# Transformer layer on image patch tokens with attention for selected tokens

A Trainium2 kernel in raw Bass, and a series of changes to it. Each change is traced through the code, then its result is given.

The kernel works on 64 images in 16 groups of `GB` = 4, and each engine runs `body` for 21 periods, all but the sync queue walking a list of `stage:step:lag` entries so that several groups are in flight at once. The sync queue loads image tiles, the vector and GpSimd engines sum them into patches, the tensor engine does every projection, transpose and feed-forward matmul in the PSUM banks `psA`, `psC`, `psF`, `psO` and `psS`, and the scalar engine applies Gelu and exponentials and copies banks out. Before the periods a setup phase folds the weights together; the first two groups have their patch sums spread by `spread_sums` on the tensor engine and reduced by `add_spread` on the vector engine. Counting semaphores order everything: a producer increments its stage's count, and a consumer waits for a number, mostly the one that `at(group, name)` gives. The tensor engine reuses a bank only behind a wait for the count of the engine that read it.

## The inputs

The reference program's inputs, by name, type and shape:

~~~text
x: float32 [64, 12, 224, 224]
L0_tok_channel_weights: float32 [12, 192]
L0_attn_Wqkv_w: float32 [192, 576]
L0_attn_Wqkv_b: float32 [576]
L0_attn_sel_w: float32 [192, 2]
L0_attn_sel_b: float32 [2]
L0_attn_out_w: float32 [192, 192]
L0_attn_out_b: float32 [192]
L0_attn_temperature: float32 [1]
L0_ffn_in_weight: float32 [768, 192]
L0_ffn_in_bias: float32 [768]
L0_ffn_out_weight: float32 [768, 192]
~~~

## The kernel

This version passes the check below. Parts that the changes do not touch are left out, as marked.

~~~python
import numpy as np
import concourse.bass as bass
from concourse import mybir
from contextlib import ExitStack
B, C, IMG, PATCH, D, HEADS, HID = 64, 12, 224, 16, 192, 12, 768
N = IMG // PATCH
T = N * N
HD = D // HEADS
KSEL = int(np.ceil(np.sqrt(T)))
GB = 4
NG = B // GB
BC = GB * C
SLOTS = GB * KSEL
HALF = T // 2
GT = GB * T
Z1 = BC
ZR = 64
PR = ZR
FR = PR + BC
AUX = 3
PF = BC + 1
TMC = 2 * BC + GB * AUX
FC = PR + TMC
W1 = C + 1
PAIRS = 8
WPART_OF = [0, 1, 2, 0, 1, 2, 0, 1]
SK = PAIRS * W1
DH = D // 2
HP = HEADS // 2
ROWS = 2 * SLOTS
ODD = 64
KM = ZR + SLOTS
PROWS = ODD + SLOTS
HT = HID // 128
HA = 4
FT = 7
FP = T // FT
OT = GB * FP
QR = 4
QB = QR * IMG
NQ = GB * C * IMG // QR // 128
TQ = 3
XT = NQ // TQ
NT = NG * XT
ADDED = (3,)
HALVED = (0, 5)
EARLY = (0,)
END = NG + 5
MM = HT + 1
NF1 = 2 * HT
EPS = 1e-5
NEG = -10000.0
COLS = {}
# ... lines 54 to 59 left out
NCOLS = _at
def constants():
    k = np.zeros((128, NCOLS), np.float32)
    def col(name):
        a, b = COLS[name]
        return k[:, a:b]
# ... lines 66 to 89 left out
    def __init__(self, sem, names):
        self.sem, self.names = sem, names.split()
    def at(self, group, name):
        return group * len(self.names) + (self.names.index(name) + 1)
def program(nc, x, cw, wqkv, bqkv, selw, selb, ow, ob, temp, w1t, b1, w2, consts, e48, e13r, out):
    f32, bf16, i32 = mybir.dt.float32, mybir.dt.bfloat16, mybir.dt.int32
    ALU, ACT, AX = mybir.AluOpType, mybir.ActivationFunctionType, mybir.AxisListType
# ... lines 97 to 99 left out
    scratch = nc.dram_tensor("patch_sums", (NG, 128, NQ * N), f32, kind="Internal").ap()
    sums_in = scratch.rearrange("g p q -> g (p q)").rearrange("g (r q) -> g r q", r=BC)
    with ExitStack() as ctx:
        def sb(name, shape, dt=f32):
            return ctx.enter_context(nc.sbuf_tensor(name, shape, dt))
        def ps(name):
            return ctx.enter_context(nc.psum_tensor(name, [128, 512], f32))
        def sem(name):
            return ctx.enter_context(nc.semaphore(name))
        K = sb("K", [128, NCOLS])
        def kc(name, rows=128):
            a, b = COLS[name]
            return K[0:rows, a:b]
# ... lines 113 to 119 left out
        OB = sb("OB", [ZR, D])
# ... lines 121 to 123 left out
        TMR = sb("TMR", [PF, TMC])
# ... lines 125 to 128 left out
        X = [sb(f"X{k}", [128, TQ * QB // (2 if k in ADDED else 1)]) for k in range(XT)]
        R = sb("R", [128, 2, NQ * N])
        Praw = sb("Praw", [BC, 2, NQ * 128 * N // BC])
        Pt = sb("Pt", [BC, 2, T])
        P = [sb(f"P{i}", [PF, T]) for i in range(2)]
        FM = [sb(f"FM{i}", [KM, T]) for i in range(2)]
# ... lines 135 to 138 left out
        TS = sb("TS", [HALF, 2, 1 + GB])
# ... lines 140 to 144 left out
        F = [sb(f"F{i}", [HALF, 2, FC]) for i in range(2)]
        v26, d1, d2 = (sb(n, [HALF, 4 * GB, W1]) for n in ("v26", "d1", "d2"))
        SP = sb("SP", [HALF, 4 * GB, PAIRS, W1], bf16)
# ... lines 148 to 150 left out
        ZY = sb("ZY", [FR, SLOTS])
        UB = sb("UB", [KM, HP, 2, SLOTS])
        Sm = sb("Sm", [ROWS, HP, T])
        mx, nm, rsum, rinv = (sb(n, [ROWS, HP]) for n in ("mx", "nm", "rsum", "rinv"))
        ET = sb("ET", [HALF, 2 * HP, ROWS])
# ... lines 156 to 162 left out
        XH = sb("XH", [DH + 1, 2, ROWS])
        actS = sb("actS", [128, HT, 2 * ODD])
        OS = [sb(f"OS{i}", [SLOTS, D]) for i in range(2)]
# ... lines 166 to 179 left out
        psS = ctx.enter_context(nc.psum_tensor("psS", [128, 3, 512], f32))
# ... lines 181 to 226 left out
        def periods(body):
            for p in range(END):
                body(0, p)
        def by_itself(engine):
            engine.sem_inc(passed, 1)
        def active(g):
            return not isinstance(g, int) or 0 <= g < NG
        def exists(g):
            return not isinstance(g, int) or g >= 0
        def follows(g):
            return not isinstance(g, int) or g < NG
        def landed(group, par):
            return (group - par) * 8 + 16
        def tile_in(g, k):
            return xg[bass.ds(g, 1), :, k * TQ * QB:(k + 1) * TQ * QB]
        def half_rows(g, k, h):
            return tile_in(g, k).rearrange("o p (q r w) -> (o p) q r w", q=TQ, r=2)[:, :, h, :]
        def half_tile(k):
            return X[k][:, :].rearrange("p (q w) -> p q w", q=TQ)
        def spread_in(g):
            return (psC, psS[:, 2]) if g else psO
        def pieces():
            half = HALF * 4
            for bank in range(2):
                for a in range(3):
                    at = 0
                    while at < half:
                        k, off = divmod((2 * a + bank) * half + at, NQ * N)
                        n = min(NQ * N - off, half - at)
                        yield bank, a, k, off, at, n, (a, at) == (0, 0), (a, at + n) == (2, half)
                        at += n
        def pair_of(i, k, lag):
            return 2 * i + (k - int(lag)) // 2
        def features(u):
            f = F[u % 2]
            return (f[:, :, PR:FR].rearrange("p k (b c) -> p k b c", b=GB),
                    f[:, :, FR + BC:FC].rearrange("p k (b c) -> p k b c", b=GB))
        def kb(t):
            return t.rearrange("p (k b) -> p k b", k=2)
        def by_c(t):
            return kb(t).unsqueeze(3).broadcast_to([HALF, 2, GB, C])
        def loaded(g):
            return (g + 1) * 16
        def by_tile(t):
            return t[:, :].rearrange("p (i m) -> p i m", i=FT)
        def tokens_by_tile(ap):
            return ap.rearrange("p (m i) -> p i m", i=FT)
# ... lines 274 to 305 left out
        def _(sp):
            def first_weights(t):
                if t == 2:
                    sp.dma_start(W1T[0:DH, :, :], w1t.rearrange("(k d) n -> d k n", k=2)).then_inc(w_ffn, 16)
                elif t == 4:
                    sp.dma_start(Wqkv[0:DH, :, :], wqkv.rearrange("(k d) n -> d k n", k=2)).then_inc(w_att, 16)
                    sp.dma_start(Wo[:, :, :], ow.rearrange("(h d) e -> d h e", h=HEADS)).then_inc(w_att, 16)
                elif t == 6:
                    sp.dma_start(OB[:, :], ob.to_broadcast([ZR, D])).then_inc(w_ob, 16)
            def body(i, k):
                g = 4 * i + k - 1
                for t in (3, 0, 1, 2, 4, 5, 6) if isinstance(g, int) and g == 0 else range(XT):
                    if active(g + 1):
                        if exists(g) and not (isinstance(g, int) and g == 0 and t in ADDED):
                            sp.wait_ge(dve_L, XT * g + t + 1)
                        if t in ADDED and not exists(g):
                            sp.dma_start(X3, tile_in(g + 1, t).rearrange("o p q -> (o p) q")).then_inc(x_whole, 16)
                        elif t in ADDED:
                            sp.dma_start(half_tile(t), half_rows(g + 1, t, 0)).then_inc(x_in[t], 16)
                        else:
                            sp.dma_start(X[t][:, :], tile_in(g + 1, t).rearrange("o p q -> (o p) q")).then_inc(x_in[t], 16)
                    if not exists(g):
                        first_weights(t)
                    elif isinstance(g, int) and g == 0 and t == 1:
                        sp.dma_start(W2[:, :, :], w2.rearrange("(h p) e -> p h e", h=HT)).then_inc(w_out, 16)
            sp.dma_start(K[:, :], consts).then_inc(w_cw, 16)
            periods(body)
            for r in range(2):
                sp.wait_ge(sums_out[r], landed(NG - 4 + r, r))
                sp.wait_ge(y_out[r], landed(NG - 2 + r, r))
                sp.wait_ge(scat[r], landed(NG - 2 + r, r))
        @block.gpsimd
        def _(pool):
            def add_halves(g, t):
                pool.wait_ge(x_in[t], loaded(g - 1))
                by_itself(pool)
                pool.dma_start(half_tile(t), half_rows(g, t, 1), accum_op=ALU.add).then_inc(x_added[t], 16)
            def halve(g, t, done):
                pool.wait_ge(x_in[t], loaded(g))
                v = X[t][:, :].rearrange("p (q r w) -> p q r w", q=TQ, r=QR)
                pool.tensor_tensor(v[:, :, 0:2, :], v[:, :, 0:2, :], v[:, :, 2:4, :], ALU.add).then_inc(done[t], 1)
            def sum_quarters(g, r):
# ... lines 348 to 354 left out
                pool.wait_ge(pool_P.sem, pool_P.at(g - 2, "q23"))
                pool.wait_ge(pe_A.sem, pe_A.at(g - 2, "tm"))
                pool.tensor_tensor(P[r][0:BC, :], Pt[:, 0, :], Pt[:, 1, :], ALU.add).then_inc(pool_P.sem, 1)
            def store_chosen(g, k, e, q):
                pool.wait_ge(dve_C.sem, dve_C.at(q, f"os{e}"))
                pool.wait_ge(y_out[e], landed(g, e))
                by_itself(pool)
                pool.indirect_dma_start(orows, bass.IndirectOffsetOnAxis(ap=idx[k][:, 0:1], axis=0), OS[e][:, :], None
                                        ).then_inc(scat[e], 16)
# ... lines 364 to 379 left out
            def body(i, k):
                for what in plan:
                    stage, step, lag = what.split(":")
                    g, u = 4 * i + k - int(lag), (k - int(lag)) % 4
                    if not active(g) or (isinstance(g, int) and (g == 0 or g == 1 and stage in "PXH")):
                        continue
                    if stage == "X":
                        add_halves(g, int(step))
                    elif stage == "H":
                        halve(g, int(step), x_halved)
                    elif stage == "P":
                        sum_quarters(g, u % 2)
                    elif stage == "K":
                        stage_K(g, u, step)
                    elif stage == "A":
                        second_variance(pool, g)
                    elif u % 2:
                        for e in range(2):
                            store_chosen(g - 1 + e, u - 1 + e, e, pair_of(i, k, lag))
            for t in EARLY:
                halve(0, t, early)
            add_halves(1, 3)
            halve(1, 0, x_halved)
            for part in ("v", "d1", "d2"):
                stage_K(0, 0, part)
            halve(1, 5, x_halved)
            periods(body)
        @block.tensor
        def _(pe):
            def bias_first(k):
                return slice(0, DH + 1) if k == 0 else slice(0, DH)
            def weights():
                pe.wait_ge(w_cw, NW_CW * 16)
                pe.wait_ge(dve_W.sem, dve_W.at(0, "rp"))
                pe.matmul(psC[0:SK, 0:D], copies[:, 0:SK], cw0[:, :], start=True, stop=True)
                mm = pe.matmul(psA[0:FR, 0:D], copies[:, SK:SK + FR], cw0[:, :], start=True, stop=True)
                mm.then_inc(pe_W.sem, 1)
                pe.wait_ge(dve_W.sem, dve_W.at(0, "bw1"))
                for k in range(2):
                    mm = pe.transpose(psC[0:DH, k * SK:k * SK + SK], WcS[:, k * DH:k * DH + DH], kc("ident")[0:SK, 0:SK])
                mm.then_inc(pe_W.sem, 1)
                for k in range(2):
                    mm = pe.transpose(psA[0:DH, k * FR:k * FR + FR], WcR[:, k * DH:k * DH + DH], kc("ident")[0:FR, 0:FR])
                mm.then_inc(pe_W.sem, 1)
                pe.wait_ge(dve_W.sem, dve_W.at(0, "ws"))
                for k in range(2):
                    mm = pe.matmul(psO[0][0:BC, 0:BC], WT4[0:DH, k, 0:BC], WT4[0:DH, k, 0:BC], start=(k == 0), stop=(k == 1))
                mm.then_inc(pe_W.sem, 1)
                pe.wait_ge(w_sel, NW_SEL * 16)
                for k in range(2):
                    mm = pe.matmul(psO[1][0:ZR, 0:2], WT4[bias_first(k), k, 0:ZR], Wsel[bias_first(k), k, :],
                                   start=(k == 0), stop=(k == 1))
                mm.then_inc(pe_W.sem, 1)
                pe.wait_ge(w_ffn, NW_FFN * 16)
                for n in range(2):
                    for k in range(2):
                        mm = pe.matmul((psF, psC)[n][0:SK, 0:HID // 2], WST[bias_first(k), k, :],
                                       W1T[bias_first(k), k, n * HID // 2:(n + 1) * HID // 2], start=(k == 0), stop=(k == 1))
                mm.then_inc(pe_W.sem, 1)
                pe.wait_ge(w_att, NW_ATT * 16)
                pe.wait_ge(act_W.sem, act_W.at(0, "m1"))
                banks = [(psS[:, 0], psS[:, 1]), (psS[:, 2], psA[:, :]), (psC[:, :], psF[:, :])]
                for m in range(3):
                    for h in range(HEADS):
                        to = banks[m][h // HP][0:HD, (h % HP) * ZR:(h % HP) * ZR + ZR]
                        for k in range(2):
                            mm = pe.matmul(to, Wqkv[bias_first(k), k, m * D + h * HD:m * D + h * HD + HD],
                                           WT4[bias_first(k), k, 0:ZR], start=(k == 0), stop=(k == 1))
                    mm.then_inc(pe_W.sem, 1)
                    if m == 1:
                        spread_sums(0)
                        pe.wait_ge(act_W.sem, act_W.at(0, "k"))
                        step_A(0, 0, "tm")
            def spread_sums(g):
                pe.wait_ge(dve_L, XT * g + XT)
                pe.wait_ge(dve_W.sem, dve_W.at(0, "tmb"))
                pe.wait_ge(act_W.sem, act_W.at(0, "ini"))
                for bank, a, k, off, at, n, first, last in pieces():
                    mm = pe.matmul(spread_in(g)[bank][0:BC, at:at + n], pick[:, k, 2 - a:2 - a + BC], R[:, g, off:off + n],
                                   start=first, stop=last)
                mm.then_inc(pe_P, 1)
            def weights_attention():
                pe.wait_ge(act_W.sem, act_W.at(0, "v"))
                for h in range(HEADS):
                    mm = pe.matmul((psO[0] if h < HP else psO[1])[0:ZR, (h % HP) * ZR:(h % HP) * ZR + ZR],
                                   MqT[:, h, :], MkT[:, h, :], start=True, stop=True)
                mm.then_inc(pe_W.sem, 1)
                for h in range(HEADS):
                    j = h % HP
                    r = ZR * (h // HP)
                    mm = pe.matmul(psS[r:r + ZR, j // 2, (j % 2) * D:(j % 2) * D + D], MvT[:, h, :], Wo[:, h, :],
                                   start=True, stop=True)
                mm.then_inc(pe_W.sem, 1)
            def step_A(g, u, name):
                r = u % 2
                if name == "tm":
                    if isinstance(g, int) and g < 2:
                        pe.wait_ge(dve_P, 2 * g + 2)
                    else:
                        pe.wait_ge(pool_P.sem, pool_P.at(g - 2, "p"))
                    if exists(g - 1):
                        pe.wait_ge(dve_A.sem, dve_A.at(g - 1, "S2"))
                    for k in range(2):
                        mm = pe.matmul(psA[0:HALF, k * TMC:(k + 1) * TMC], P[r][:, k * HALF:(k + 1) * HALF], TMR[:, :],
                                       start=True, stop=True)
                elif name == "zt":
                    pe.wait_ge(dve_A.sem, dve_A.at(g, "z"))
                    by_itself(pe)
                    for k in range(2):
                        mm = pe.transpose(psA[0:ZR, k * HALF:(k + 1) * HALF], F[r][:, k, 0:ZR], kc("ident")[0:HALF, 0:HALF])
                elif name == "sl":
                    pe.wait_ge(dve_A.sem, dve_A.at(g, "sel"))
                    pe.wait_ge(act_K.sem, act_K.at(g, "k2"))
                    for k in range(2):
                        mm = pe.transpose(psA[0:GB, k * HALF:(k + 1) * HALF], TS[:, k, 1:1 + GB], kc("ident")[0:HALF, 0:HALF])
                else:
                    pe.wait_ge(dve_A.sem, dve_A.at(g, "sr"))
                    for k in range(2):
                        mm = pe.matmul(psA[0:HALF, 400 + k * GB:400 + (k + 1) * GB], srow[:, k * HALF:(k + 1) * HALF],
                                       kc("ident")[0:GB, 0:GB], start=True, stop=True)
                mm.then_inc(pe_A.sem, 1)
            def step_K(g, u, name):
                k = int(name[2]) - 1
                pe.wait_ge(act_K.sem, act_K.at(g, "k1" if k else "L"))
                if not k:
                    pe.wait_ge(act_A.sem, act_A.at(g, "fm"))
                to = psA[:, :].bitcast(bf16)
                for n in range(2 * GB):
                    c0 = (n % GB) * T + (n // GB) * HALF
                    mm = pe.transpose(to[0:SK, c0:c0 + HALF], SP[:, 2 * n + k, :, :].rearrange("p n c -> p (n c)"),
                                      identb[0:HALF, 0:HALF])
                mm.then_inc(pe_K.sem, 1)
# ... lines 512 to 532 left out
            def step_S(g, u, name):
                r = u % 2
                if name == "sc":
                    pe.wait_ge(act_A.sem, act_A.at(g, "fm"))
                    pe.wait_ge(dve_G.sem, dve_G.at(g, "ub1"))
                    pe.wait_ge(act_G.sem, act_G.at(g, "rs"))
                    for j in range(HP):
                        mm = pe.matmul(psS[0:ROWS, j // 2, (j % 2) * T:(j % 2 + 1) * T],
# ... lines 541 to 555 left out
            def step_at(g, j):
                if j == 0:
                    pe.wait_ge(dve_S.sem, dve_S.at(g, "g1"))
                    if isinstance(g, int) and g < 2:
                        pe.wait_ge(dve_W.sem, dve_W.at(0, "ob"))
                mm = pe.matmul(psS[0:SLOTS, 0, 0:D], G2[:, j, :], B2[:, j, :], start=(j == 0), stop=(j == HP - 1))
                if j == HP - 1:
                    mm.then_inc(pe_S.sem, 1)
            def step_C(q, name):
# ... lines 565 to 570 left out
                elif name in ("fa", "fb"):
                    pe.wait_ge(act_C.sem, act_C.at(q, "XH" if name == "fa" else "ga"))
                    for h in range(HA) if name == "fa" else range(HA, HT):
                        for k in range(2):
# ... lines 575 to 581 left out
            def step_F1(g, u, n):
                if n == 0:
                    pe.wait_ge(act_K.sem, act_K.at(g, "k1"))
                    if isinstance(g, int) and g == 0:
                        pe.wait_ge(dve_W.sem, dve_W.at(0, "alM"))
                if exists(g if n else g - 1):
                    pe.wait_ge(act_F1.sem, act_F1.at(g if n else g - 1, f"n{(n - 1) % NF1}"))
                pe.matmul(psF[:, 0:GT // 2], M1S[:, (n // 2) * 128:(n // 2 + 1) * 128],
                          Stk1[u % 2][:, (n % 2) * (GT // 2):(n % 2 + 1) * (GT // 2)], start=True, stop=True).then_inc(pe_F1.sem, 1)
            def step_F2(g, u, i, m):
                to = psO[(i + u) % 2][0:OT, 0:D]
                if m == 0:
                    if i == 0 and isinstance(g, int) and g == 0:
                        pe.wait_ge(w_out, 16)
                        pe.wait_ge(dve_W.sem, dve_W.at(0, "alR"))
                    if i == 0:
                        pe.wait_ge(act_F1.sem, act_F1.at(g, f"n{NF1 - 1}"))
                    if exists(g if i >= 2 else g - 1):
                        pe.wait_ge(act_F2.sem, act_F2.at(g if i >= 2 else g - 1, f"o{(i - 2) % FT}"))
                if m < HT:
                    pe.matmul(to, act_sb[u % 2][:, m, i * OT:(i + 1) * OT], W2[:, m, :], start=(m == 0), stop=False)
                else:
                    if i == 0:
                        pe.wait_ge(act_K.sem, act_K.at(g, "k2"))
                    pe.matmul(to, Stk2[u % 2][:, i * OT:(i + 1) * OT], RS[:, :], start=False, stop=True).then_inc(pe_F2.sem, 1)
            first = ("K:tr1:1 K:tr2:1 f:0:1 A:sl:1 f:1:1 f:2:1 f:3:1 f:4:1 f:5:1 f:6:1 f:7:1 P:1:0 A:st:1 f:8:1 "
                     "f:9:1 A:tm:0 G:ga:1 f:10:1 f:11:1 o:0.0:1 o:0.1:1 o:0.2:1 G:u:1 o:1.0:1 o:1.1:1 o:1.2:1 "
                     "o:2.0:1 S:sc:1 o:2.1:1 o:2.2:1").split()
            plan = ("A:zt:1 o:1.1:2 o:1.2:2 o:2.0:2 o:2.1:2 S:et:2 o:2.2:2 o:3.0:2 o:3.1:2 S:g:2 o:3.2:2 K:tr1:1 "
                    "o:4.0:2 o:4.1:2 K:tr2:1 f:0:1 at:0:2 A:sl:1 at:1:2 o:4.2:2 f:1:1 at:2:2 f:2:1 o:5.0:2 f:3:1 "
                    "A:st:1 o:5.1:2 f:4:1 G:ga:1 f:5:1 o:5.2:2 f:6:1 G:u:1 f:7:1 o:6.0:2 C:xt:2 f:8:1 o:6.1:2 C:fa:2 "
                    "f:9:1 S:sc:1 f:10:1 o:6.2:2 f:11:1 C:fb:2 A:tm:0 o:0.0:1 o:0.1:1 o:0.2:1 C:f2:2 o:1.0:1").split()
            def body(i, k):
                for what in first if isinstance(i, int) and k == 1 else plan:
                    stage, step, lag = what.split(":")
                    g, u = 4 * i + k - int(lag), (k - int(lag)) % 4
                    if isinstance(g, int) and g == 0 and k == 2 and stage == "o" and step[0] in "12":
                        continue
                    if not active(g) or (step in ("tm", "zt") and isinstance(g, int) and g == 0):
                        continue
                    if stage == "P":
                        spread_sums(g)
                    elif stage == "C":
                        if u % 2:
                            step_C(pair_of(i, k, lag), step)
                    elif stage == "o":
                        for m in {0: (0, 1), 1: (2, 3), 2: (4, 5, 6)}[int(step[2])]:
                            step_F2(g, u, int(step[0]), m)
                    elif stage == "f":
                        step_F1(g, u, int(step))
                    elif stage == "at":
                        step_at(g, 2 * int(step))
                        step_at(g, 2 * int(step) + 1)
                    else:
                        {"A": step_A, "G": step_G, "K": step_K, "S": step_S}[stage](g, u, step)
            weights()
            step_A(0, 0, "zt")
            weights_attention()
            pe.wait_ge(act_W.sem, act_W.at(0, "b2"))
            periods(body)
        @block.scalar
        def _(act):
            def weights():
                act.dma_start(cw0[:, :], cw).then_inc(w_cw, 16)
                act.dma_start(WST[DH:DH + 1, 0, :], e13r).then_inc(w_cw, 16)
                act.dma_start(WT4[DH:DH + 1, 0, :], e48).then_inc(w_cw, 16)
                act.dma_start(Wsel[0:DH, :, :], selw.rearrange("(k d) n -> d k n", k=2)).then_inc(w_sel, 16)
                act.dma_start(Wsel[DH:DH + 1, 0, :], selb).then_inc(w_sel, 16)
                act.dma_start(temp_sb[:, :], temp.to_broadcast([ZR, 1])).then_inc(w_sel, 16)
                act.dma_start(W1T[DH:DH + 1, 0, :], b1).then_inc(w_ffn, 16)
                act.dma_start(Wqkv[DH:DH + 1, 0, :], bqkv).then_inc(w_att, 16)
# ... lines 653 to 664 left out
            def first_group():
                act.wait_ge(pe_W.sem, pe_W.at(0, "m1"))
                for k in range(2):
                    ins = act.activation(M1f[:, k * HID // 2:(k + 1) * HID // 2], (psF, psC)[k][0:SK, 0:HID // 2], ACT.Copy)
                ins.then_inc(act_W.sem, 1)
                banks = [(psS[:, 0], psS[:, 1]), (psS[:, 2], psA[:, :]), (psC[:, :], psF[:, :])]
                for m in range(3):
                    name, to = [("q", MqT), ("k", MkT), ("v", MvT)][m]
                    act.wait_ge(pe_W.sem, pe_W.at(0, name))
                    for k in range(2):
                        ins = act.activation(to[:, k * HP:(k + 1) * HP, :],
                                             banks[m][k][0:HD, 0:HP * ZR].rearrange("p (h c) -> p h c", h=HP), ACT.Copy)
                    ins.then_inc(act_W.sem, 1)
                step_A(0, 0, "fm")
                step_A(0, 0, "e")
                act.activation(warm[:, :], kc("ones", 1)[:, 0:1], ACT.Gelu)
                act.wait_ge(pe_W.sem, pe_W.at(0, "a4"))
                for k in range(2):
                    ins = act.activation(A4[:, k * HP:(k + 1) * HP, :], psO[k][0:ZR, 0:HP * ZR]
                                         .rearrange("p (h c) -> p h c", h=HP), ACT.Copy, scale=float(HD) ** -0.5)
                ins.then_inc(act_W.sem, 1)
                for name in "HML":
                    step_K(0, 0, name)
                act.wait_ge(pe_W.sem, pe_W.at(0, "b2"))
                for k in range(3):
                    ins = act.activation(B2[:, 2 * k:2 * k + 2, :].rearrange("p j e -> p (j e)"), psS[:, k, 0:2 * D], ACT.Copy)
                ins.then_inc(act_W.sem, 1)
            def step_A(g, u, name):
                if name == "e":
                    act.wait_ge(dve_A.sem, dve_A.at(g, "D0"))
                    act.activation(Ex2[:, :, :], Dm[:, :, :], ACT.Exp).then_inc(act_A.sem, 1)
                else:
                    act.wait_ge(pe_A.sem, pe_A.at(g, "zt"))
                    if exists(g - 2):
                        act.wait_ge(pe_S.sem, pe_S.at(g - 2, "sc"))
                    act.activation(FM[u % 2][0:ZR, :], psA[0:ZR, 0:T], ACT.Copy).then_inc(act_A.sem, 1)
            def step_K(g, u, name):
                if name in "HML":
                    act.wait_ge(pool_K.sem, pool_K.at(g, {"H": "w", "M": "d1", "L": "d2"}[name]))
                    if name == "H" and exists(g - 1):
                        act.wait_ge(pe_K.sem, pe_K.at(g - 1, "tr2"))
                    src, n0, n1 = {"H": (v26, 0, 3), "M": (d1, 3, 6), "L": (d2, 6, 8)}[name]
                    act.activation(SP[:, :, n0:n1, :], src[:, :, :].unsqueeze(2).broadcast_to([HALF, 4 * GB, n1 - n0, W1]),
                                   ACT.Copy).then_inc(act_K.sem, 1)
                elif name == "k1":
                    act.wait_ge(pe_K.sem, pe_K.at(g, "tr1"))
                    if exists(g - 2):
                        act.wait_ge(pe_F1.sem, pe_F1.at(g - 2, f"n{NF1 - 1}"))
                    act.activation(by_tile(Stk1[u % 2]), tokens_by_tile(psA[:, :].bitcast(bf16)[0:SK, 0:GT]), ACT.Copy).then_inc(act_K.sem, 1)
                else:
                    act.wait_ge(pe_K.sem, pe_K.at(g, "tr2"))
                    if exists(g - 2):
                        act.wait_ge(pe_F2.sem, pe_F2.at(g - 2, f"o{FT - 1}"))
                    act.activation(by_tile(Stk2[u % 2]), tokens_by_tile(psA[:, :].bitcast(bf16)[0:SK, 0:GT]), ACT.Copy).then_inc(act_K.sem, 1)
            def step_R(g, u, name):
                r = u % 2
# ... lines 721 to 728 left out
            def step_G(g, u, name):
                act.wait_ge(pe_G.sem, pe_G.at(g, "rs"))
                act.activation(res[:, :], psS[0:SLOTS, 0, D:2 * D], ACT.Copy).then_inc(act_G.sem, 1)
            def step_S(g, u, name):
                if name[0] == "e":
# ... lines 734 to 742 left out
                else:
                    act.wait_ge(pe_S.sem, pe_S.at(g, "et"))
                    for n in range(3):
                        act.activation(ET[:, 4 * n:4 * n + 4, :], psS[0:HALF, n, 0:4 * ROWS]
                                       .rearrange("p (k s) -> p k s", k=4), ACT.Copy).then_inc(act_S.sem, 1)
            def step_C(q, name):
                if name == "XH":
                    act.wait_ge(pe_C.sem, pe_C.at(q, "xt"))
                    act.activation(XH[0:DH, :, :].rearrange("p k (e s) -> p k e s", e=2),
                                   psC[0:DH, 0:256].rearrange("p (k e s) -> p k e s", k=2, e=2)[:, :, :, 0:SLOTS],
                                   ACT.Copy).then_inc(act_C.sem, 1)
                else:
                    act.wait_ge(pe_C.sem, pe_C.at(q, "fa" if name == "ga" else "fb"))
                    h0, h1_ = (0, HA) if name == "ga" else (HA, HT)
                    act.activation(actS[:, h0:h1_, :].rearrange("p h (e s) -> p h e s", e=2)[:, :, :, 0:SLOTS],
                                   psC[:, 0:(h1_ - h0) * ROWS].rearrange("p (h e s) -> p h e s", e=2, s=SLOTS),
                                   ACT.Gelu).then_inc(act_C.sem, 1)
            def step_F1(g, u, n):
                act.wait_ge(pe_F1.sem, pe_F1.at(g, f"n{n}"))
                if n == 0 and isinstance(g, int) and g == 0:
                    act.wait_ge(dve_W.sem, dve_W.at(0, "alM"))
                act.activation(act_sb[u % 2][:, n // 2, (n % 2) * (GT // 2):(n % 2 + 1) * (GT // 2)],
                               psF[:, 0:GT // 2], ACT.Gelu).then_inc(act_F1.sem, 1)
            def step_F2(g, u, i):
                act.wait_ge(pe_F2.sem, pe_F2.at(g, f"o{i}"))
                if i == 0 and exists(g - 2):
                    act.wait_ge(y_out[u % 2], landed(g - 2, u % 2))
                act.activation(obuf[u % 2][:, i, :], psO[(i + u) % 2][0:OT, 0:D], ACT.Copy).then_inc(act_F2.sem, 1)
                if i == FT - 1:
                    act.wait_ge(act_F2.sem, act_F2.at(g, f"o{i}"))
                    act.dma_start(og[bass.ds(g, 1)].rearrange("o p q -> (o p) q"),
                                  obuf[u % 2][:, :, :].rearrange("p i e -> p (i e)")).then_inc(y_out[u % 2], 16)
            first = ("K:k1:1 K:k2:1 f:0:1 f:1:1 f:2:1 f:3:1 f:4:1 f:5:1 f:6:1 f:7:1 f:8:1 f:9:1 f:10:1 f:11:1 "
                     "O:0:1 G:rs:1 O:1:1 S:e0:1 S:e1:1 S:e2:1 S:e3:1 S:e4:1 S:e5:1").split()
            plan = ("O:0:2 S:n:2 A:fm:1 O:1:2 A:e:1 S:t:2 K:H:1 K:M:1 O:2:2 K:L:1 K:k1:1 R:st:0 K:k2:1 f:0:1 O:3:2 "
                    "f:1:1 f:2:1 O:4:2 f:3:1 f:4:1 R:ld:0 f:5:1 O:5:2 f:6:1 f:7:1 G:rs:1 C:XH:2 f:8:1 f:9:1 C:ga:2 "
                    "f:10:1 O:6:2 f:11:1 C:gb:2 S:e0:1 S:e1:1 S:e2:1 S:e3:1 S:e4:1 S:e5:1").split()
            def body(i, k):
                for what in first if isinstance(i, int) and k == 1 else plan:
                    stage, step, lag = what.split(":")
                    g, u = 4 * i + k - int(lag), (k - int(lag)) % 4
                    if isinstance(g, int) and g == 0 and k == 2 and stage == "O" and step in "01":
                        continue
                    if not active(g) or (isinstance(g, int) and (stage == "R" and g < 2)):
                        continue
                    if stage == "C":
                        if u % 2:
                            step_C(pair_of(i, k, lag), step)
                    elif stage == "O":
                        step_F2(g, u, int(step))
                    elif stage == "f":
                        step_F1(g, u, int(step))
                    else:
                        {"A": step_A, "G": step_G, "K": step_K, "R": step_R, "S": step_S}[stage](g, u, step)
            weights()
            constants_spread()
# ... lines 799 to 801 left out
        def _(dve):
# ... lines 803 to 815 left out
            def weights_first():
# ... lines 817 to 825 left out
                dve.wait_ge(pe_W.sem, pe_W.at(0, "rep"))
                dve.tensor_reduce(mean_s[:, :], psC[0:SK, 0:D], AX.X, ALU.add).then_inc(dve_W.sem, 1)
                dve.wait_ge(dve_W.sem, dve_W.at(0, "ms"))
                dve.tensor_scalar(mean_s[:, :], mean_s[:, :], 1.0 / D, None, ALU.mult).then_inc(dve_W.sem, 1)
                dve.wait_ge(dve_W.sem, dve_W.at(0, "ms2"))
                dve.tensor_scalar(WcS[:, :], psC[0:SK, 0:D], mean_s[:, 0:1], None, ALU.subtract).then_inc(dve_W.sem, 1)
                dve.wait_ge(dve_W.sem, dve_W.at(0, "wcs"))
                dve.tensor_scalar(WS[:, :], WcS[:, :], kc("e13", SK), None, ALU.add).then_inc(dve_W.sem, 1)
# ... lines 834 to 841 left out
            def weights_moments():
                dve.wait_ge(pe_W.sem, pe_W.at(0, "ws"))
                dve.tensor_copy(WT4[0:DH, :, :], psA[0:DH, 0:2 * FR].rearrange("p (k c) -> p k c", k=2)).then_inc(dve_W.sem, 1)
                dve.tensor_copy(WST[0:DH, :, :], psC[0:DH, 0:2 * SK].rearrange("p (k c) -> p k c", k=2)).then_inc(dve_W.sem, 1)
            def weights_tokens():
                dve.wait_ge(pe_W.sem, pe_W.at(0, "c"))
# ... lines 848 to 851 left out
                dve.wait_ge(pe_W.sem, pe_W.at(0, "sel"))
                dve.tensor_copy(sel_raw[:, :], psO[1][0:ZR, 0:2]).then_inc(dve_W.sem, 1)
                dve.wait_ge(dve_W.sem, dve_W.at(0, "raw"))
                dve.tensor_tensor(sel_d[:, :], sel_raw[:, 1:2], sel_raw[:, 0:1], ALU.subtract).then_inc(dve_W.sem, 1)
# ... lines 856 to 860 left out
                dve.wait_ge(dve_W.sem, dve_W.at(0, "s1"))
                dve.tensor_copy(TMR[0:BC, 0:BC], kc("ident")[0:BC, 0:BC]).then_inc(dve_W.sem, 1)
                aux = TMR[:, 2 * BC:TMC].rearrange("p (b c) -> p b c", c=AUX)
                dve.tensor_copy(aux[:, :, 2], kc("f0", PF)[:, 0:GB]).then_inc(dve_W.sem, 1)
# ... lines 865 to 868 left out
            def weights_bias():
                dve.wait_ge(act_W.sem, act_W.at(0, "b2"))
                dve.wait_ge(w_ob, 16)
                dve.scalar_tensor_tensor(out=B2[0:ZR, 0, :], in0=OB[:, :], scalar=kc("f0", ZR)[:, 0:1], in1=B2[0:ZR, 0, :],
                                         op0=ALU.mult, op1=ALU.add).then_inc(dve_W.sem, 1)
# ... lines 874 to 893 left out
            def sum_tile(g, r, t):
# ... lines 895 to 900 left out
                elif t in ADDED:
                    dve.wait_ge(x_whole if first else x_added[t], 16 if first else loaded(g - 1))
                else:
                    dve.wait_ge(x_in[t], loaded(g))
                if t == 0 and isinstance(g, int) and g in (2, 3):
                    dve.wait_ge(pe_P, g - 1)
# ... lines 907 to 926 left out
            def stage_A(g, u, part):
# ... lines 928 to 930 left out
                if part == "var":
                    dve.wait_ge(pe_A.sem, pe_A.at(g, "tm"))
                    if exists(g - 2):
                        dve.wait_ge(pe_S.sem, pe_S.at(g - 2, "g"))
# ... lines 935 to 953 left out
                elif part == "sel":
# ... lines 955 to 958 left out
                    if exists(g - 1):
                        dve.wait_ge(pe_G.sem, pe_G.at(g - 1, "ga"))
                    dve.wait_ge(dve_A.sem, dve_A.at(g, "rden"))
                    dve.tensor_tensor(TS[:, :, 1:1 + GB], kb(Ex2[:, 1, :]), kb(sc["rden"][:, :]), ALU.mult).then_inc(dve_A.sem, 1)
                elif part == "top":
                    dve.wait_ge(pe_A.sem, pe_A.at(g, "sl"))
                    by_itself(dve)
                    dve.max(m8a[:, :], psA[0:GB, 0:T]).then_inc(dve_A.sem, 1)
# ... lines 967 to 983 left out
                else:
                    dve.wait_ge(pe_A.sem, pe_A.at(g, "st"))
                    col = psA[0:HALF, 400:400 + 2 * GB]
                    for d in range(2):
# ... lines 988 to 991 left out
            def stage_G(g, u, part):
                if part == "ga":
                    dve.wait_ge(pe_G.sem, pe_G.at(g, "ga"))
                    dve.tensor_tensor(ZY[:, :], psS[0:FR, 0, 0:SLOTS], kc("bmzy", FR), ALU.mult).then_inc(dve_G.sem, 1)
                    if exists(g - 2):
                        dve.wait_ge(pe_S.sem, pe_S.at(g - 2, "sc"))
                    dve.tensor_scalar(FM[u % 2][ZR:KM, :], kc("iota")[ZR:KM, :], psS[ZR:KM, 0, ZR:ZR + 1], None, ALU.is_gt).then_inc(dve_G.sem, 1)
                    dve.tensor_tensor(dsm[:, :], psS[0:SLOTS, 0, ZR + 1:ZR + 1 + GB], kc("bmt", SLOTS), ALU.mult).then_inc(dve_G.sem, 1)
                    if exists(g - 4):
                        dve.wait_ge(scat[u % 2], landed(g - 4, u % 2))
                    if exists(g - 1):
                        dve.wait_ge(dve_G.sem, dve_G.at(g - 1, "bs"))
                    dve.tensor_tensor(idx[u][:, :], psS[0:SLOTS, 0, ZR:ZR + 1], base[:, :], ALU.add).then_inc(dve_G.sem, 1)
                    dve.wait_ge(dve_G.sem, dve_G.at(g, "dm"))
                    dve.tensor_reduce(dsel[:, :], dsm[:, :], AX.X, ALU.add).then_inc(dve_G.sem, 1)
                    dve.tensor_scalar(base[:, :], base[:, :], float(GT), None, ALU.add).then_inc(dve_G.sem, 1)
                else:
                    dve.wait_ge(pe_G.sem, pe_G.at(g, "u"))
# ... lines 1010 to 1012 left out
            def stage_S(g, u, part, q):
                if part == "sc":
                    dve.wait_ge(pe_S.sem, pe_S.at(g, "sc"))
                    dve.wait_ge(dve_G.sem, dve_G.at(g, "rm"))
                    dve.tensor_reduce(mx[:, :].rearrange("p (k j) -> p k j", k=3),
                                      psS[0:ROWS, :, 0:2 * T].rearrange("p k (j t) -> p k j t", j=2), AX.X, ALU.max).then_inc(dve_S.sem, 1)
                    dve.wait_ge(dve_S.sem, dve_S.at(g, "mx"))
                    dve.tensor_scalar(nm[:, :], mx[:, :], -1.0, None, ALU.mult).then_inc(dve_S.sem, 1)
                elif part == "ri":
                    dve.wait_ge(act_S.sem, act_S.at(g, "e5"))
                    dve.reciprocal(rinv[:, :], rsum[:, :]).then_inc(dve_S.sem, 1)
                elif part == "g":
# ... lines 1025 to 1029 left out
                else:
# ... lines 1031 to 1033 left out
                    dve.wait_ge(pe_S.sem, pe_S.at(g, "at"))
                    dve.wait_ge(act_G.sem, act_G.at(g, "rs"))
                    dve.scalar_tensor_tensor(out=h1[r:r + SLOTS, :], in0=psS[0:SLOTS, 0, 0:D], scalar=dsel[:, 0:1], in1=res[:, :],
                                             op0=ALU.mult, op1=ALU.add).then_inc(dve_S.sem, 1)
            def stage_C(q, g, part):
# ... lines 1039 to 1049 left out
                else:
                    dve.wait_ge(pe_C.sem, pe_C.at(q, "f2"))
                    for e in range(2):
                        if exists(g - 3 + e):
                            dve.wait_ge(scat[e], landed(g - 3 + e, e))
                        r = ODD * e
                        dve.tensor_tensor(OS[e][:, :], psC[r:r + SLOTS, 0:D], h1[r:r + SLOTS, :], ALU.add).then_inc(dve_C.sem, 1)
            def add_spread(g):
                dve.wait_ge(pe_P, g + 1)
                for h in range(2):
                    dve.tensor_reduce(P[g][0:BC, h * HALF:(h + 1) * HALF].rearrange("p (i j) -> p i j", j=N),
                                      spread_in(g)[h][0:BC, 0:4 * HALF].rearrange("p (i d j) -> p i j d", d=4, j=N), AX.X, ALU.add
                                      ).then_inc(dve_P, 1)
# ... lines 1063 to 1088 left out
            def body(i, k):
                for what in first if isinstance(i, int) and k == 2 else plan:
                    stage, step, lag = what.split(":")
                    g, u = 4 * i + k - int(lag), (k - int(lag)) % 4
                    if not active(g):
                        continue
                    if stage == "L":
                        if not (isinstance(g, int) and g < 2):
                            sum_tile(g, u % 2, int(step))
                    elif isinstance(i, int) and k < 2:
                        continue
                    elif stage == "S":
                        if step == "g" and isinstance(g, int) and g == 0:
                            weights_bias()
                        stage_S(g, u, step, pair_of(i, k, lag))
                    elif stage == "C":
                        if u % 2:
                            stage_C(pair_of(i, k, lag), g, step)
                    else:
                        {"A": stage_A, "G": stage_G}[stage](g, u, step)
# ... lines 1109 to 1111 left out
NW_CW = 4
NW_SEL = 3
NW_FFN = 2
NW_ATT = 3
def kernel(x, L0_tok_channel_weights, L0_attn_Wqkv_w, L0_attn_Wqkv_b, L0_attn_sel_w, L0_attn_sel_b, L0_attn_out_w,
# ... lines 1117 to 1131 left out
    args = [nc.dram_tensor(k, v.shape, mybir.dt.from_np(v.dtype), kind="ExternalInput").ap() for k, v in arrays.items()]
    args.append(nc.dram_tensor("out_0", (B, T, D), mybir.dt.float32, kind="ExternalOutput").ap())
# ... lines 1134 to 1136 left out
~~~

## The check

Each version is built for the chip and then run in the instruction-level simulator with its race detector on. The run must end, and the outputs must be finite and agree with the reference within bounds. A version can fail by a data race (a PSUM bank conflict among them), a semaphore race, a deadlock, NaN or inf, wrong values, a read of memory that it has not written, or a refusal by the build. The simulator fills memory that was never written with NaN and refuses most reads of bytes that still belong to an earlier tile.

## Change 1, to the kernel above

This one passes the check and is taken as given; some later changes start from it.

~~~diff
--- before.py
+++ after.py
@@ -408,6 +408,9 @@
         def _(pe):
             def bias_first(k):
                 return slice(0, DH + 1) if k == 0 else slice(0, DH)
+            def keep_clock(n):
+                for _ in range(n):
+                    pe.matmul(psF[:, GT // 2:512], kc("ident"), kc("ident")[:, 0:512 - GT // 2], start=True, stop=True)
             def weights():
                 pe.wait_ge(w_cw, NW_CW * 16)
                 pe.wait_ge(dve_W.sem, dve_W.at(0, "rp"))
~~~

## Change 2, on top of change 1

~~~diff
--- before.py
+++ after.py
@@ -433,12 +433,14 @@
                     mm = pe.matmul(psO[1][0:ZR, 0:2], WT4[bias_first(k), k, 0:ZR], Wsel[bias_first(k), k, :],
                                    start=(k == 0), stop=(k == 1))
                 mm.then_inc(pe_W.sem, 1)
+                keep_clock(8)
                 pe.wait_ge(w_ffn, NW_FFN * 16)
                 for n in range(2):
                     for k in range(2):
                         mm = pe.matmul((psF, psC)[n][0:SK, 0:HID // 2], WST[bias_first(k), k, :],
                                        W1T[bias_first(k), k, n * HID // 2:(n + 1) * HID // 2], start=(k == 0), stop=(k == 1))
                 mm.then_inc(pe_W.sem, 1)
+                keep_clock(16)
                 pe.wait_ge(w_att, NW_ATT * 16)
                 pe.wait_ge(act_W.sem, act_W.at(0, "m1"))
                 banks = [(psS[:, 0], psS[:, 1]), (psS[:, 2], psA[:, :]), (psC[:, :], psF[:, :])]
@@ -450,7 +452,9 @@
                                            WT4[bias_first(k), k, 0:ZR], start=(k == 0), stop=(k == 1))
                     mm.then_inc(pe_W.sem, 1)
                     if m == 1:
+                        keep_clock(8)
                         spread_sums(0)
+                        keep_clock(14)
                         pe.wait_ge(act_W.sem, act_W.at(0, "k"))
                         step_A(0, 0, "tm")
             def spread_sums(g):
@@ -607,8 +611,9 @@
                     if i == 0:
                         pe.wait_ge(act_K.sem, act_K.at(g, "k2"))
                     pe.matmul(to, Stk2[u % 2][:, i * OT:(i + 1) * OT], RS[:, :], start=False, stop=True).then_inc(pe_F2.sem, 1)
-            first = ("K:tr1:1 K:tr2:1 f:0:1 A:sl:1 f:1:1 f:2:1 f:3:1 f:4:1 f:5:1 f:6:1 f:7:1 P:1:0 A:st:1 f:8:1 "
-                     "f:9:1 A:tm:0 G:ga:1 f:10:1 f:11:1 o:0.0:1 o:0.1:1 o:0.2:1 G:u:1 o:1.0:1 o:1.1:1 o:1.2:1 "
+            first = ("K:tr1:1 W:3:0 K:tr2:1 f:0:1 W:3:0 A:sl:1 f:1:1 W:2:0 f:2:1 W:2:0 f:3:1 W:2:0 f:4:1 W:2:0 f:5:1 "
+                     "W:2:0 f:6:1 W:2:0 f:7:1 P:1:0 A:st:1 f:8:1 W:2:0 f:9:1 A:tm:0 G:ga:1 f:10:1 W:2:0 f:11:1 W:2:0 "
+                     "o:0.0:1 o:0.1:1 o:0.2:1 G:u:1 o:1.0:1 o:1.1:1 o:1.2:1 "
                      "o:2.0:1 S:sc:1 o:2.1:1 o:2.2:1").split()
             plan = ("A:zt:1 o:1.1:2 o:1.2:2 o:2.0:2 o:2.1:2 S:et:2 o:2.2:2 o:3.0:2 o:3.1:2 S:g:2 o:3.2:2 K:tr1:1 "
                     "o:4.0:2 o:4.1:2 K:tr2:1 f:0:1 at:0:2 A:sl:1 at:1:2 o:4.2:2 f:1:1 at:2:2 f:2:1 o:5.0:2 f:3:1 "
@@ -620,6 +625,11 @@
                     g, u = 4 * i + k - int(lag), (k - int(lag)) % 4
                     if isinstance(g, int) and g == 0 and k == 2 and stage == "o" and step[0] in "12":
                         continue
+                    if stage == "W":
+                        keep_clock(int(step))
+                        continue
+                    if k == 2 and step in ("et", "g"):
+                        keep_clock(6 if step == "et" else 4)
                     if not active(g) or (step in ("tm", "zt") and isinstance(g, int) and g == 0):
                         continue
                     if stage == "P":
@@ -639,7 +649,9 @@
                         {"A": step_A, "G": step_G, "K": step_K, "S": step_S}[stage](g, u, step)
             weights()
             step_A(0, 0, "zt")
+            keep_clock(3)
             weights_attention()
+            keep_clock(6)
             pe.wait_ge(act_W.sem, act_W.at(0, "b2"))
             periods(body)
         @block.scalar
~~~

The change calls `keep_clock` in the setup, in period 1 and in period 2, issuing extra matmuls into the upper columns of bank `psF`. Two things are to be checked: whether the scalar engine's copy of `psF` into `M1f` is kept apart from the 16 matmuls issued before the `m1` wait, and whether its Gelu reads of `psF` are kept apart from the `W` matmuls between `f` steps.

The call `keep_clock(16)` stands behind the sixth `mm.then_inc(pe_W.sem, 1)`, which is `m1`, and ahead of `pe.wait_ge(act_W.sem, act_W.at(0, "m1"))`. Its matmuls increment nothing and write columns 392 to 511 of `psF` on all 128 partitions. The scalar engine may begin copying `psF[0:SK, 0:HID // 2]`, which is 104 partitions by 384 columns, into `M1f` as soon as `pe_W` reaches 6.

The same increment therefore releases the read and precedes the 16 writes, and the tensor engine waits for `m1` only after issuing them. The columns are disjoint, but the Trainium skill's PSUM page says that two engines on one bank and 32-partition quadrant collide whichever bytes they touch. This is a data race.

Between `f` steps there is a second fault. `step_F1` increments `pe_F1`, a `W` entry writes `psF` with no wait, and the Gelu released by that increment reads `psF[:, 0:GT // 2]`; the `act_F1` wait sits in the next `step_F1`. The first fault is met first, since `weights()` runs before `periods(body)`.

Verdict: it fails with a data race.

Result: the version failed with a data race.

~~~text
PsumBankConflict: PSUM bank conflict (core 0): Activation READ(psF) and the earlier PE WRITE(psF) both use PSUM bank 0, partitions 0-31, and nothing orders them: the earlier instruction is PE instruction #32 and engine Activation is only synchronized with PE instructions through #22. Two engines may not access one 2048-byte PSUM bank within the same 32-partition quadrant at the same time, reads included and whether or not their bytes overlap (here partitions 0-127 on PE and 0-103 on Activation): the bank is one single-ported RAM per partition and the hardware does not arbitrate. On trn2 the NEFF runs to completion and NRT reports TRAINIUM_NC_ERROR_TYPE_PSUM_COLLISION (NRT_EXEC_COMPLETED_WITH_ERR, code 1004), a colliding read can return corrupted data and a colliding Activation or DVE write is mostly dropped; measured for every pairing of a PE write, an Activation read or write and a DVE read or write in one block, clean across quadrants and across banks. Order the two with a semaphore wait, or put them on different banks. (neuron-cc's scheduler fences such pairs, in a pass concourse does not run; Tile serializes the accesses to each PSUM bank.)
[cut]
~~~

## Change 3, to the kernel above

This one passes the check and is taken as given; a later change starts from it.

~~~diff
--- before.py
+++ after.py
@@ -408,6 +408,9 @@
         def _(pe):
             def bias_first(k):
                 return slice(0, DH + 1) if k == 0 else slice(0, DH)
+            def keep_clock(n, bank):
+                for _ in range(n):
+                    pe.matmul(bank[:, 0:128], kc("ident"), kc("ident"), start=True, stop=True)
             def weights():
                 pe.wait_ge(w_cw, NW_CW * 16)
                 pe.wait_ge(dve_W.sem, dve_W.at(0, "rp"))
~~~

## Change 4, on top of change 3

~~~diff
--- before.py
+++ after.py
@@ -433,6 +433,7 @@
                     mm = pe.matmul(psO[1][0:ZR, 0:2], WT4[bias_first(k), k, 0:ZR], Wsel[bias_first(k), k, :],
                                    start=(k == 0), stop=(k == 1))
                 mm.then_inc(pe_W.sem, 1)
+                keep_clock(8, psS[:, 2])
                 pe.wait_ge(w_ffn, NW_FFN * 16)
                 for n in range(2):
                     for k in range(2):
@@ -620,6 +621,11 @@
                     g, u = 4 * i + k - int(lag), (k - int(lag)) % 4
                     if isinstance(g, int) and g == 0 and k == 2 and stage == "o" and step[0] in "12":
                         continue
+                    if stage in ("W", "w"):
+                        keep_clock(int(step), psC if stage == "W" else psO[0])
+                        continue
+                    if k == 2 and step in ("et", "g"):
+                        keep_clock(6 if step == "et" else 4, psC)
                     if not active(g) or (step in ("tm", "zt") and isinstance(g, int) and g == 0):
                         continue
                     if stage == "P":
~~~

The change issues eight `keep_clock` matmuls into `psS[:, 2]` before the `w_ffn` wait, handles stages `W` and `w`, and adds matmuls into `psC` ahead of `et` and `g` where `k == 2`. Two things are to be checked: whether `add_spread(1)` has finished reading `psC` before those later matmuls, and whether `psS[:, 2]` holds nothing still needed when the first eight run.

`add_spread(1)` reads `psC` in its first reduction and `psS[:, 2]` in its second, and each of its two reductions increments `dve_P`; `add_spread(0)` contributes two more. In period 1 the list `first` holds `A:tm:0` with `g` = 1, whose `step_A` runs `pe.wait_ge(dve_P, 2 * g + 2)`, a wait for 4. The added matmuls into `psC` need `k == 2`, one period later on the same engine, so all four reductions are done. `step_C`, the next user of `psC`, runs only for odd `u`; at lag 2 that is first group 1 in period 3, so the matmuls of period 2 destroy nothing.

The eight matmuls into `psS[:, 2]` come after matmuls and transposes that went to `psC`, `psA`, `psO[0]` and `psO[1]`. The next contents of `psS[:, 2]` are the `k` products, each begun with `start=(k == 0)`, and the scalar engine reads them into `MkT` only behind `pe_W` `k`. The Trainium skill's PSUM page has matmul writes land in issue order, so those products replace the filler.

Neither list contains a `W` or `w` entry, so that branch is not taken.

Verdict: it passes the check.

Result: the version passed the check.

## Change 5, on top of change 4

~~~diff
--- before.py
+++ after.py
@@ -440,6 +440,7 @@
                         mm = pe.matmul((psF, psC)[n][0:SK, 0:HID // 2], WST[bias_first(k), k, :],
                                        W1T[bias_first(k), k, n * HID // 2:(n + 1) * HID // 2], start=(k == 0), stop=(k == 1))
                 mm.then_inc(pe_W.sem, 1)
+                keep_clock(16, psS[:, 2])
                 pe.wait_ge(w_att, NW_ATT * 16)
                 pe.wait_ge(act_W.sem, act_W.at(0, "m1"))
                 banks = [(psS[:, 0], psS[:, 1]), (psS[:, 2], psA[:, :]), (psC[:, :], psF[:, :])]
@@ -451,7 +452,9 @@
                                            WT4[bias_first(k), k, 0:ZR], start=(k == 0), stop=(k == 1))
                     mm.then_inc(pe_W.sem, 1)
                     if m == 1:
+                        keep_clock(8, psF)
                         spread_sums(0)
+                        keep_clock(14, psF)
                         pe.wait_ge(act_W.sem, act_W.at(0, "k"))
                         step_A(0, 0, "tm")
             def spread_sums(g):
@@ -608,8 +611,9 @@
                     if i == 0:
                         pe.wait_ge(act_K.sem, act_K.at(g, "k2"))
                     pe.matmul(to, Stk2[u % 2][:, i * OT:(i + 1) * OT], RS[:, :], start=False, stop=True).then_inc(pe_F2.sem, 1)
-            first = ("K:tr1:1 K:tr2:1 f:0:1 A:sl:1 f:1:1 f:2:1 f:3:1 f:4:1 f:5:1 f:6:1 f:7:1 P:1:0 A:st:1 f:8:1 "
-                     "f:9:1 A:tm:0 G:ga:1 f:10:1 f:11:1 o:0.0:1 o:0.1:1 o:0.2:1 G:u:1 o:1.0:1 o:1.1:1 o:1.2:1 "
+            first = ("K:tr1:1 W:3:0 K:tr2:1 f:0:1 W:3:0 A:sl:1 f:1:1 W:2:0 f:2:1 W:2:0 f:3:1 W:2:0 f:4:1 W:2:0 f:5:1 "
+                     "W:2:0 f:6:1 W:2:0 f:7:1 P:1:0 A:st:1 f:8:1 w:2:0 f:9:1 A:tm:0 G:ga:1 f:10:1 w:2:0 f:11:1 w:2:0 "
+                     "o:0.0:1 o:0.1:1 o:0.2:1 G:u:1 o:1.0:1 o:1.1:1 o:1.2:1 "
                      "o:2.0:1 S:sc:1 o:2.1:1 o:2.2:1").split()
             plan = ("A:zt:1 o:1.1:2 o:1.2:2 o:2.0:2 o:2.1:2 S:et:2 o:2.2:2 o:3.0:2 o:3.1:2 S:g:2 o:3.2:2 K:tr1:1 "
                     "o:4.0:2 o:4.1:2 K:tr2:1 f:0:1 at:0:2 A:sl:1 at:1:2 o:4.2:2 f:1:1 at:2:2 f:2:1 o:5.0:2 f:3:1 "
~~~

The change adds `keep_clock` matmuls into `psS[:, 2]` and `psF` inside `weights`, and puts `W` and `w` entries, which write `psC` and `psO[0]`, into the list `first`. Two things are to be checked: whether the `psF` matmuls around `spread_sums(0)` follow the scalar engine's read into `M1f`, and whether the `w` matmuls follow the last reads of `psO[0]` by `add_spread(0)` and the `A4` copy.

The `M1f` copies read `psF` and then `psC`, and the second of them increments `act_W` to `m1`. The Trainium skill's PSUM page calls the scalar engine's queue strict FIFO. The tensor engine runs `pe.wait_ge(act_W.sem, act_W.at(0, "m1"))` before the loop over `m`, and the two `psF` calls sit in its `m == 1` branch, so both follow that read. The next values in `psF` are the `v` products of `m == 2`, begun with `start=(k == 0)` and read into `MvT` behind `pe_W` `v`. The 16 matmuls ahead of the `m1` wait go to `psS[:, 2]`, another bank than the `M1f` copies read.

`add_spread(0)` increments `dve_P` twice, and `step_A(0, 0, "tm")` waits for 2 inside `weights`. The `A4` copy's increment of `act_W` precedes that of `b2`, for which the tensor engine waits before `periods(body)`. Both reads of `psO[0]` are over when the `w` entries run in period 1, and `o:0.0:1` afterwards restarts the bank.

The `W` entries write `psC` only before `P:1:0`, behind the `v` wait in `weights_attention`; `spread_sums(1)` then starts afresh with `start=True`.

Verdict: it passes the check.

Result: the version passed the check.

## Change 6, on top of change 1

~~~diff
--- before.py
+++ after.py
@@ -433,6 +433,7 @@
                     mm = pe.matmul(psO[1][0:ZR, 0:2], WT4[bias_first(k), k, 0:ZR], Wsel[bias_first(k), k, :],
                                    start=(k == 0), stop=(k == 1))
                 mm.then_inc(pe_W.sem, 1)
+                keep_clock(8)
                 pe.wait_ge(w_ffn, NW_FFN * 16)
                 for n in range(2):
                     for k in range(2):
@@ -450,7 +451,9 @@
                                            WT4[bias_first(k), k, 0:ZR], start=(k == 0), stop=(k == 1))
                     mm.then_inc(pe_W.sem, 1)
                     if m == 1:
+                        keep_clock(8)
                         spread_sums(0)
+                        keep_clock(14)
                         pe.wait_ge(act_W.sem, act_W.at(0, "k"))
                         step_A(0, 0, "tm")
             def spread_sums(g):
@@ -607,8 +610,9 @@
                     if i == 0:
                         pe.wait_ge(act_K.sem, act_K.at(g, "k2"))
                     pe.matmul(to, Stk2[u % 2][:, i * OT:(i + 1) * OT], RS[:, :], start=False, stop=True).then_inc(pe_F2.sem, 1)
-            first = ("K:tr1:1 K:tr2:1 f:0:1 A:sl:1 f:1:1 f:2:1 f:3:1 f:4:1 f:5:1 f:6:1 f:7:1 P:1:0 A:st:1 f:8:1 "
-                     "f:9:1 A:tm:0 G:ga:1 f:10:1 f:11:1 o:0.0:1 o:0.1:1 o:0.2:1 G:u:1 o:1.0:1 o:1.1:1 o:1.2:1 "
+            first = ("K:tr1:1 W:3:0 K:tr2:1 f:0:1 W:3:0 A:sl:1 f:1:1 W:2:0 f:2:1 W:2:0 f:3:1 W:2:0 f:4:1 W:2:0 f:5:1 "
+                     "W:2:0 f:6:1 W:2:0 f:7:1 P:1:0 A:st:1 f:8:1 W:2:0 f:9:1 A:tm:0 G:ga:1 f:10:1 W:2:0 f:11:1 W:2:0 "
+                     "o:0.0:1 o:0.1:1 o:0.2:1 G:u:1 o:1.0:1 o:1.1:1 o:1.2:1 "
                      "o:2.0:1 S:sc:1 o:2.1:1 o:2.2:1").split()
             plan = ("A:zt:1 o:1.1:2 o:1.2:2 o:2.0:2 o:2.1:2 S:et:2 o:2.2:2 o:3.0:2 o:3.1:2 S:g:2 o:3.2:2 K:tr1:1 "
                     "o:4.0:2 o:4.1:2 K:tr2:1 f:0:1 at:0:2 A:sl:1 at:1:2 o:4.2:2 f:1:1 at:2:2 f:2:1 o:5.0:2 f:3:1 "
@@ -620,6 +624,11 @@
                     g, u = 4 * i + k - int(lag), (k - int(lag)) % 4
                     if isinstance(g, int) and g == 0 and k == 2 and stage == "o" and step[0] in "12":
                         continue
+                    if stage == "W":
+                        keep_clock(int(step))
+                        continue
+                    if k == 2 and step in ("et", "g"):
+                        keep_clock(6 if step == "et" else 4)
                     if not active(g) or (step in ("tm", "zt") and isinstance(g, int) and g == 0):
                         continue
                     if stage == "P":
@@ -639,7 +648,9 @@
                         {"A": step_A, "G": step_G, "K": step_K, "S": step_S}[stage](g, u, step)
             weights()
             step_A(0, 0, "zt")
+            keep_clock(3)
             weights_attention()
+            keep_clock(6)
             pe.wait_ge(act_W.sem, act_W.at(0, "b2"))
             periods(body)
         @block.scalar
~~~

The change calls `keep_clock` at several points of the setup and of periods 1 and 2, issuing extra matmuls into the upper columns of `psF`. Two things are to be checked: whether the `W` matmuls between `f` steps are kept apart from the scalar engine's Gelu reads of `psF`, and whether `keep_clock(3)` before `weights_attention` is kept apart from its copy of `psF` into `MvT`.

`step_F1` increments `pe_F1` on its matmul, and that count releases the scalar engine's Gelu of `psF[:, 0:GT // 2]`. A `W:2:0` entry such as the one behind `f:1:1` writes columns 392 to 511 of the same bank at once, while the wait for `act_F1` lies in the next `step_F1`. Those reads and writes are unordered, which is a fault, but it lies in period 1, behind the whole setup.

In the last round of `weights`, `m` = 2, the products go to `psC` and `psF` and `pe_W` reaches `v`. The scalar engine then copies `psC` and, second, `psF[0:16, 0:384]` into `MvT`, and only that second copy raises `act_W` to `v`. The tensor engine, which has waited for `act_W` only up to `k`, goes on to `step_A(0, 0, "zt")`, whose wait is for the vector engine's `z`, and then to `keep_clock(3)`.

The wait for `act_W` `v` is the first line of `weights_attention`, behind those three matmuls. They write `psF` on all 128 partitions while the copy of partitions 0 to 15 may still be reading. Same bank, same quadrant, no order: a data race, met already in the setup.

Verdict: it fails with a data race.

Result: the version failed with a data race.

~~~text
PsumBankConflict: PSUM bank conflict (core 0): PE WRITE(psF) and the earlier Activation READ(psF) both use PSUM bank 0, partitions 0-31, and nothing orders them: the earlier instruction is Activation instruction #23 and engine PE is only synchronized with Activation instructions through #21. Two engines may not access one 2048-byte PSUM bank within the same 32-partition quadrant at the same time, reads included and whether or not their bytes overlap (here partitions 0-15 on Activation and 0-127 on PE): the bank is one single-ported RAM per partition and the hardware does not arbitrate. On trn2 the NEFF runs to completion and NRT reports TRAINIUM_NC_ERROR_TYPE_PSUM_COLLISION (NRT_EXEC_COMPLETED_WITH_ERR, code 1004), a colliding read can return corrupted data and a colliding Activation or DVE write is mostly dropped; measured for every pairing of a PE write, an Activation read or write and a DVE read or write in one block, clean across quadrants and across banks. Order the two with a semaphore wait, or put them on different banks. (neuron-cc's scheduler fences such pairs, in a pass concourse does not run; Tile serializes the accesses to each PSUM bank.)
[cut]
~~~
